# A change to a kernel

A Trainium2 kernel in raw Bass. Each change is traced through the code before it is run; then its result is given, and at the end why.

## The inputs

From the reference program:

~~~python
kernel_name = 'mk_sandwich_d1_jaxref_r8_b5ac5e'
~~~

The reference program's inputs, by name, type and shape:

~~~text
L0_attn_x: float32 [8, 256, 128]
L0_attn_Wq: float32 [128, 128]
L0_attn_bq: float32 [128]
L0_attn_Wk: float32 [128, 128]
L0_attn_bk: float32 [128]
L0_attn_Wv: float32 [128, 128]
L0_attn_bv: float32 [128]
L0_attn_q_conv: float32 [128, 4]
L0_attn_k_conv: float32 [128, 4]
L0_attn_v_conv: float32 [128, 4]
L0_attn_Wa: float32 [128, 16]
L0_attn_ba: float32 [16]
L0_attn_Wb: float32 [128, 16]
L0_attn_bb: float32 [16]
L0_attn_Wg: float32 [128, 128]
L0_attn_bg: float32 [128]
L0_attn_gn_scale: float32 [128]
L0_attn_gn_bias: float32 [128]
L0_attn_Wo: float32 [128, 128]
L0_attn_bo: float32 [128]
L0_ffn_norm_weight: float32 [128]
L0_ffn_router_weight: float32 [8, 128]
L0_ffn_gate_up_weight: float32 [8, 704, 128]
L0_ffn_down_weight: float32 [8, 128, 352]
L0_ffn_residual_alpha: float32 []
~~~

## The kernel

This version passes the check below. Parts that the changes do not touch are left out, as marked.

~~~python
import concourse.bass as bass
from concourse import mybir
from contextlib import ExitStack
F32 = mybir.dt.float32
I32 = mybir.dt.int32
BF16 = mybir.dt.bfloat16
ALU = mybir.AluOpType
ACT = mybir.ActivationFunctionType
AX = mybir.AxisListType
P = 128
B, S = 8, 256
H, D = 16, 8
NE, HID = 8, 352
C = 8
NH = 2
SH = S // NH
CH = SH // C
NC = S // C
T = B * S // P
G = 4
TG = T // G
N = TG * P
KW = 4
PAD = S + KW - 1
LN_EPS, GN_EPS, RMS_EPS, QK_EPS = 1e-5, 1e-5, 1e-6, 1e-6
HC = [(0, 128), (128, 128), (256, 96)]
NLOW = C * (C - 1) // 2
LOW = [sum(C - 1 - k for k in range(i)) for i in range(C)]
DB = 32
NB = S // DB
CB = DB // C
SLOTS = D + C
RING = 4
DL = D // 2
ROUND = 1.5 * 2 ** 23
NT = (B * S * 2 + NE * (P - 1)) // P
RG = 8
SLOTS_DVE = [1, 3, 5, 7, 8, 9, 10, 11, 12]
Q, K, V, AB = range(4)
ORDER = [(g, w) for h in range(NH) for g, w in (
    (2 * h, Q), (2 * h, K), (2 * h + 1, Q), (2 * h + 1, K), (2 * h, AB), (2 * h + 1, AB), (2 * h, V), (2 * h + 1, V))]
CONVOLVED = [p for p in ORDER if p[1] != AB]
def nth(p):
    return ORDER.index(p) + 1
def nth_convolved(p):
    return CONVOLVED.index(p) + 1
class Steps:
    def __init__(self, eng, sem):
        self.eng, self.sem, self.n = eng, sem, 0
    def step(self, ins):
        ins.then_inc(self.sem, 1)
        self.n = self.n + 1
    def link(self, ins):
        self.step(ins)
        self.eng.wait_ge(self.sem, self.n)
    def wait(self):
        self.eng.wait_ge(self.sem, self.n)
def group(g):
    return g // 2, TG * (g % 2)
def out_product(eng, slots, s, n, qn, states, us, aq_low, aq_diag, signal):
    dst = slots[:, s].rearrange("p (c r) d -> p r c d", r=C)
    c0, c1 = n * CB, (n + 1) * CB
    if s < D:
        eng.tensor_tensor(
            slots[:, s].rearrange("p (c r) d -> p c r d", r=C),
            states[:, c0:c1, :].rearrange("p c (d e) -> p c d e", d=D)[:, :, :, s].unsqueeze(2).broadcast_to([P, CB, C, D]),
            qn[:, n * DB:(n + 1) * DB, s:s + 1].rearrange("p (c r) a -> p c r a", r=C).broadcast_to([P, CB, C, D]),
            ALU.mult).then_inc(signal, 1)
        return
    i = s - D
    u = us[:, n * DB:(n + 1) * DB, :].rearrange("p (c r) d -> p r c d", r=C)
    eng.tensor_tensor(dst[:, i], u[:, i], aq_diag[:, i, c0:c1].unsqueeze(2).broadcast_to([P, CB, D]),
                      ALU.mult).then_inc(signal, 1)
    if i < C - 1:
        m = C - 1 - i
        eng.tensor_tensor(dst[:, i + 1:C], u[:, i:i + 1].broadcast_to([P, m, CB, D]),
                          aq_low[:, LOW[i]:LOW[i] + m, c0:c1].unsqueeze(3).broadcast_to([P, m, CB, D]),
                          ALU.mult).then_inc(signal, 1)
def products(s):
    return 2 if D <= s < SLOTS - 1 else 1
def build(nc, x, Wq, bq, Wk, bk, Wv, bv, q_conv, k_conv, v_conv, Wa, ba, Wb, bb, Wg, bg,
          gn_scale, gn_bias, Wo, bo, norm_w, router_t, gu_t, down_t, res_alpha, conv_rows, head_mask, batch_mask, out):
    ctx = ExitStack()
    with ctx:
        def sb(name, shape):
            return ctx.enter_context(nc.sbuf_tensor(name, shape, F32))
        def sem(name):
            return ctx.enter_context(nc.semaphore(name))
        qkv_d = nc.dram_tensor("qkv_scratch", [NH, 3, B, P, SH], F32, kind="Internal").ap()
        ab_d = nc.dram_tensor("ab_scratch", [NH, 2, B, H, SH], F32, kind="Internal").ap()
        o_d = nc.dram_tensor("o_scratch", [NB, B, P, DB], F32, kind="Internal").ap()
        nm_d = nc.dram_tensor("expert_inputs", [B * S, P], F32, kind="Internal").ap()
        y_d = nc.dram_tensor("expert_rows", [2 * B * S + NT * P, P], F32, kind="Internal").ap()
        w_proj = sb("w_proj", [P, 4, P])
        w_tap = sb("w_tap", [P, 3, KW, P])
        w_ab = sb("w_ab", [P, 2 * H])
        w_o = sb("w_o", [P, P])
# ... lines 98 to 106 left out
        zeros = sb("zeros", [P, P])
        ident = sb("ident", [P, P])
        h_mask = sb("h_mask", [P, P])
        b_mask = sb("b_mask", [P, B])
# ... lines 111 to 116 left out
        gateT = sb("gateT", [P, B, S])
        qs = sb("qs", [P, 2, 3, TG, P])
        ab_sb = sb("ab_sb", [2 * H, B, SH])
        raw = sb("raw", [P, NH, 3, D, SH])
        ab_bh = sb("ab_bh", [P, NH, 2, SH])
        kn = sb("kn", [P, S, D])
        qn = sb("qn", [P, S, D])
# ... lines 124 to 130 left out
        slots = slots_buf[:, 0:SLOTS * DB * D].rearrange("p (s t d) -> p s t d", s=SLOTS, t=DB)
        ss = sb("ss", [P, 2, SH])
        rn = sb("rn", [P, 2, SH])
        gram = sb("gram", [P, NLOW, CH])
        aq_low = sb("aq_low", [P, NLOW, NC])
        aq_diag = sb("aq_diag", [P, C, NC])
        dec = sb("dec", [P, NLOW, NC])
        gc = sb("gc", [P, C, NC])
        gc_neg = sb("gc_neg", [P, C, CH])
        tail = sb("tail", [P, C - 1, CH])
        stats = sb("stats", [P, T, 6])
        mv = sb("mv", [P, T, 2])
# ... lines 143 to 150 left out
        l_tri = ctx.enter_context(nc.sbuf_tensor("l_tri", [P, P], BF16))
        all_ones = sb("all_ones", [P, 2 * P])
        ones_16 = ctx.enter_context(nc.sbuf_tensor("ones_16", [P, P], BF16))
# ... lines 154 to 160 left out
        onehot = ctx.enter_context(nc.sbuf_tensor("onehot", [P, NE, T, 2], BF16))
# ... lines 162 to 166 left out
        tile_ei = ctx.enter_context(nc.sbuf_tensor("tile_ei", [P, NT + 1], I32))
        col_16 = ctx.enter_context(nc.sbuf_tensor("col_16", [P, P], BF16))
        in_column_16 = ctx.enter_context(nc.sbuf_tensor("in_column_16", [P, T, 2], BF16))
        tile_of_16 = ctx.enter_context(nc.sbuf_tensor("tile_of_16", [P, T, 2], BF16))
        row_of_16 = ctx.enter_context(nc.sbuf_tensor("row_of_16", [P, T, 2], BF16))
# ... lines 172 to 174 left out
        dest = ctx.enter_context(nc.sbuf_tensor("dest", [P, NT], I32))
        src = ctx.enter_context(nc.sbuf_tensor("src", [P, NT], I32))
# ... lines 177 to 182 left out
        QK = (NLOW + C) * CH * D
        square = slots_buf[:, QK:QK + 2 * D * SH]
        kk = ring[:, 0:NLOW * CH * D].rearrange("p (m c e) -> p m c e", m=NLOW, c=CH)
        TMP = (C - 1) * CH * D
        w_tmp, u_tmp = ring[:, 0:TMP], ring[:, TMP:2 * TMP]
        qk = slots_buf[:, 0:QK].rearrange("p (m c e) -> p m c e", m=NLOW + C, c=CH)
        og = qs[:, :, :, :, :].rearrange("p a w j t -> p (a w j t)")[:, 0:S * D].rearrange(
            "p (n d t) -> p n d t", n=NB, d=D)
        sq_dump = xn[:, :, :, :].rearrange("p a j t -> p a (j t)")
# ... lines 192 to 195 left out
        h_all = kn[:, :, :].rearrange("p t d -> p (t d)").rearrange("p (i f) -> p i f", i=T)
        nm = qs[:, :, :, :, :].rearrange("p a w j t -> p (a w j t)")[:, 0:T * P].rearrange("p (i f) -> p i f", i=T)
        nm_all = us[:, :, :].rearrange("p t d -> p (t d)").rearrange("p (i f) -> p i f", i=T)
        xnT = qn[:, :, :].rearrange("p t d -> p (t d)")
        GU = 2 * HID
        FT = 2 * T
# ... lines 202 to 216 left out
        banks = ctx.enter_context(nc.psum_tensor("banks", [P, 8, N], F32))
# ... lines 218 to 232 left out
        var_ready, rstd_ready = sem("var_ready"), sem("rstd_ready")
        xn_ready, xT_psum, xnT_ready = sem("xn_ready"), sem("xT_psum"), sem("xnT_ready")
        proj_psum, edge_ready, silu_ready = sem("proj_psum"), sem("edge_ready"), sem("silu_ready")
        gate_psum, gram_psum, kk_ready = sem("gate_psum"), sem("gram_psum"), sem("kk_ready")
        v_scaled, gram_used = sem("v_scaled"), sem("gram_used")
        gate_ready, ab_moved, ab_sig = sem("gate_ready"), sem("ab_moved"), sem("ab_sig")
        sq_ready, ss_ready, root_ready = sem("sq_ready"), sem("ss_ready"), sem("root_ready")
        kq_ready = sem("kq_ready")
        decay_ready, kd_ready, qg_ready = sem("decay_ready"), sem("kd_ready"), sem("qg_ready")
# ... lines 242 to 267 left out
        N_CONV, N_BIAS, N_EARLY, N_W = 4, 9, 3, 7
        x_v = x.rearrange("(b h p) f -> h p b f", h=NH, p=P)
        @block.sync
        def _(sp):
            for g in range(G):
# ... lines 273 to 278 left out
                if g == 1:
                    sp.dma_start(w_proj[:, 3, :], Wg).then_inc(w_early, 16)
                    sp.dma_start(w_ab[:, 0:H], Wa).then_inc(w_early, 16)
                    sp.dma_start(w_ab[:, H:2 * H], Wb).then_inc(w_early, 16)
            col = lambda v: v.rearrange("(p a) -> p a", a=1)
            sp.dma_start(gn_sb[:, 0:1], col(gn_scale)).then_inc(w_in, 16)
            sp.dma_start(gn_sb[:, 1:2], col(gn_bias)).then_inc(w_in, 16)
            sp.dma_start(w_o[:, :], Wo).then_inc(w_in, 16)
            sp.dma_start(normw_sb[:, :], col(norm_w)).then_inc(w_in, 16)
            sp.dma_start(w_router[:, :], router_t).then_inc(w_in, 16)
            sp.dma_start(bo_all[:, :], bo.partition_broadcast(P)).then_inc(w_in, 16)
            sp.dma_start(alpha_sb[:, :], res_alpha.partition_broadcast(P)).then_inc(w_in, 16)
            sp.dma_start(h_mask[:, :], head_mask).then_inc(row_in, 16)
            sp.dma_start(b_mask[:, :], batch_mask).then_inc(row_in, 16)
            for g, w in CONVOLVED:
                h, b0 = group(g)
                sp.wait_ge(silu_ready, nth_convolved((g, w)))
                signal = v_out if w == V else qk_out
                sp.dma_start(qkv_d[h, w, b0:b0 + TG].rearrange("b p t -> p b t"), qs[:, g % 2, w, :, :]
                             ).then_inc(signal[h], 16)
                if g % 2 and w == K:
                    sp.wait_ge(qk_out[h], 4 * 16)
                    for u in (Q, K):
                        sp.dma_start(raw[:, h, u, :, :], qkv_d[h, u].rearrange("b (h d) t -> (b h) d t", h=H)
                                     ).then_inc(raw_in[h], 16)
                if g % 2 and w == V:
                    sp.wait_ge(v_out[h], 2 * 16)
                    sp.dma_start(raw[:, h, 2, :, :], qkv_d[h, 2].rearrange("b (h d) t -> (b h) d t", h=H)
# ... lines 307 to 309 left out
            def back(n):
                sp.wait_ge(og_out[n], 16)
                sp.dma_start(gT[:, n], o_d[n].rearrange("b p t -> p b t")).then_inc(gT_in, 16)
# ... lines 313 to 327 left out
            for g in range(G):
                sp.dma_start(y_in[g], y_d[0:2 * B * S, :].rearrange("(i p k) f -> p i k f", p=P, k=2)[:, g * TG:(g + 1) * TG]
                             ).then_inc(y_back[g], 16)
            for g in range(G):
                if g < G - 1:
                    sp.wait_ge(result_ready, g + 1)
                else:
                    sp.wait_ge(last_result, 1)
                sp.dma_start(out.rearrange("(i p) f -> p i f", p=P)[:, g * TG:(g + 1) * TG, :],
                             x_all[:, g * TG:(g + 1) * TG, :]).then_inc(out_done, 16)
            sp.wait_ge(out_done, G * 16)
        @block.scalar
        def _(act):
            col = lambda v: v.rearrange("(p a) -> p a", a=1)
            for i, v in enumerate((q_conv, k_conv, v_conv)):
                act.dma_start(conv_w[:, i, :], v).then_inc(w_bias, 16)
            for i, v in enumerate((bq, bk, bv, bg)):
                act.dma_start(bias_qkvg[:, i:i + 1], col(v)).then_inc(w_bias, 16)
            act.dma_start(bias_ab[0:H, :], col(ba)).then_inc(w_bias, 16)
            act.dma_start(bias_ab[H:2 * H, :], col(bb)).then_inc(w_bias, 16)
            def squares(h):
                act.wait_ge(raw_in[h], 2 * 16)
                nc.scalar.activation(square, raw[:, h, 0:2].rearrange("p w d t -> p (w d t)"),
                                     ACT.Square).then_inc(sq_ready, 1)
                act.wait_ge(ss_ready, h + 1)
                if h:
                    act.wait_ge(kq_ready, 2 * h)
                nc.scalar.activation(rn[:, :, :].rearrange("p w t -> p (w t)"), banks[:, 3, 0:2 * SH] if h else
                                     ss[:, :, :].rearrange("p w t -> p (w t)"), ACT.Sqrt).then_inc(root_ready, 1)
            def move_aq(h):
                act.wait_ge(qk_psum, h + 1)
                nc.scalar.copy(aq_low[:, :, h * CH:(h + 1) * CH],
                               banks[:, 6, 0:NLOW * CH].rearrange("p (m c) -> p m c", m=NLOW)).then_inc(aq_moved, 1)
                nc.scalar.copy(aq_diag[:, :, h * CH:(h + 1) * CH],
                               banks[:, 7, 0:C * CH].rearrange("p (m c) -> p m c", m=C)).then_inc(aq_moved, 1)
            def pad(g):
                h, b0 = group(g)
                act.wait_ge(xT_psum, g + 1)
                nc.scalar.copy(x_pad[:, b0:b0 + TG, KW - 1 + h * SH:KW - 1 + (h + 1) * SH],
                               banks[:, 0, :].rearrange("p (b t) -> p b t", b=TG)).then_inc(xnT_ready, 1)
            pad(0)
            pad(1)
            act.wait_ge(biases_ready, 1)
            act.wait_ge(w_bias, N_BIAS * 16)
            for g, w in ORDER:
                h, b0 = group(g)
                if (g, w) in ((0, AB), (0, V)):
                    pad(2 if w == AB else 3)
                act.wait_ge(proj_psum, nth((g, w)))
                if w == AB:
                    if g == 2:
                        act.wait_ge(ab_out[0], 32)
                    nc.scalar.activation(ab_sb[:, b0:b0 + TG, :], banks[0:2 * H, 5, :].rearrange("p (b t) -> p b t", b=TG),
                                         ACT.Identity, bias=bias_ab[:, 0:1]).then_inc(ab_moved, 1)
                    if g % 2:
                        act.wait_ge(ab_moved, g + 1)
                        nc.scalar.activation(ab_sb[:, :, :], ab_sb[:, :, :], ACT.Sigmoid).then_inc(ab_sig, 1)
                        act.wait_ge(ab_sig, h + 1)
                        for k in range(2):
                            act.dma_start(ab_d[h, k].rearrange("b h t -> h b t"),
                                          ab_sb[k * H:(k + 1) * H, :, :]).then_inc(ab_out[h], 16)
                    continue
                if h:
                    act.wait_ge((v_out if w == V else qk_out)[0], (2 if w == V else 4) * 16)
                else:
                    act.wait_ge(edge_ready, nth_convolved((g, w)) * (KW - 1))
                nc.scalar.activation(qs[:, g % 2, w].rearrange("p j t -> p (j t)"), banks[:, 1 + w, :], ACT.Silu,
                                     bias=conv_b[:, w, KW - 1:KW]).then_inc(silu_ready, 1)
                if (g, w) in ((1, V), (3, V)):
                    squares(h)
            for g in range(G):
                h, b0 = group(g)
                act.wait_ge(gate_psum, g + 1)
                nc.scalar.activation(gateT[:, b0:b0 + TG, h * SH:(h + 1) * SH],
                                     banks[:, 4 + g % 2, :].rearrange("p (b t) -> p b t", b=TG), ACT.Silu,
                                     bias=bias_qkvg[:, 3:4]).then_inc(gate_ready, 1)
            for h in range(NH):
                move_aq(h)
            act.wait_ge(decay_ready, NH)
            act.wait_ge(u_ready, NH)
            with act.Fori(0, NC // (2 * RING)) as it:
                for k in range(2 * RING):
                    if k % RING == 0:
                        act.wait_ge(scan, it * (8 * 2 * RING) + (8 * max(k - RING, 0) + 2 if k else 1))
                        nc.scalar.copy(ws[:, k:k + RING, :, :, D].rearrange("p c r d -> p (c r) d"),
                                       us[:, bass.ds(it * (2 * RING * C) + k * C, RING * C), :]).then_inc(ring_ready, 1)
                    c = it * (2 * RING) + k
                    act.wait_ge(scan, it * (8 * 2 * RING) + (8 * k + 2))
                    nc.scalar.activation(outer[:, k % 2, :, C], states[:, bass.ds(c, 1), :].rearrange("p a n -> p (a n)"),
                                         ACT.Copy, scale=gc[:, C - 1, bass.ds(c, 1)]).then_inc(carry_ready, 1)
            for n in range(NB):
                act.wait_ge(slots_used, (n + 1) * SLOTS)
                nc.scalar.activation(og[:, n], banks[:, n, 0:DB * D].rearrange("p (t d) -> p d t", d=D),
                                     ACT.Copy, accum_out=gn_part[:, 0, n:n + 1]).then_inc(og_sum, 1)
                if n >= 2:
                    act.wait_ge(og_sq, n - 1)
                nc.scalar.activation(sq_dump[:, n % 2, 0:DB * D], banks[:, n, 0:DB * D], ACT.Square,
# ... lines 425 to 439 left out
            for g in range(G):
                act.wait_ge(xT_psum, G + g + 1)
                nc.scalar.activation(xnT[:, g * N:(g + 1) * N], banks[:, g, :], ACT.Copy,
                                     scale=normw_sb[:, 0:1]).then_inc(xnT_ready, 1)
            act.wait_ge(exp_in, 2)
            nc.scalar.activation(r_p[:, :, :], r_c[:, :, :], ACT.Exp).then_inc(exp_done, 1)
            nc.scalar.activation(r_s[:, 3, :], r_s[:, 2, :], ACT.Exp).then_inc(exp_done, 1)
            def rows(j, k, first=False):
                act.wait_ge(xgT_psum, j + 1)
                if not first:
                    act.wait_ge(gu_psum, j - 1)
                nc.scalar.activation(xgT[:, k, :], banks[:, 7 * k, 0:P], ACT.Copy,
                                     scale=normw_sb[:, 0:1]).then_inc(xgT_ready, 1)
            def gate(j, k, first=False):
                act.wait_ge(gu_psum, j + 1)
                if not first:
                    act.wait_ge(down_psum, j - 1)
                nc.scalar.activation(hidden[:, k, :], banks[:, 1 + k, 0:3 * P], ACT.Silu).then_inc(gate_done, 1)
            def result(j, k, sent_rows=None):
                act.wait_ge(down_psum, j + 1)
                if sent_rows is not None:
                    act.wait_ge(y_out[k], sent_rows)
                nc.scalar.copy(y_sb[:, k, :], banks[:, 5 + k, 0:P]).then_inc(y_sb_ready, 1)
# ... lines 463 to 471 left out
            with act.Fori(0, (NT - 5) // 2) as it:
                for k in (1, 0):
                    j = it * 2 + (3 if k else 4)
                    rows(j + 1, 1 - k)
                    gate(j, k)
# ... lines 477 to 490 left out
        def _(pool):
            own = Steps(pool, pool_s)
            gp = nc.gpsimd
            own.step(gp.memset(mhalf[:, :], -0.5))
            own.link(gp.memset(ident[:, :], 0.0))
            gp.affine_select(out=ident[:, :], in_=ident[:, :], compare_op=ALU.not_equal, fill=1.0, base=0,
                             pattern=[[-1, P]], channel_multiplier=1).then_inc(const_ready, 1)
            gp.memset(x_pad[:, :, 0:KW - 1], 0.0).then_inc(const_ready, 1)
            def root(n):
                pool.wait_ge(var_ready, n + 1)
                k = (n % G) * TG
                gp.tensor_tensor(rstd[:, k:k + TG], mv[:, k:k + TG, 1], mhalf[:, :], ALU.pow).then_inc(rstd_ready, 1)
# ... lines 503 to 527 left out
            for h in range(NH):
                c0, c1 = h * CH, (h + 1) * CH
                pool.wait_ge(ab_out[h], 32)
                pool.dma_start(ab_bh[:, h, :, :], ab_d[h].rearrange("k b h t -> (b h) k t")).then_inc(ab_in[h], 16)
                pool.wait_ge(ab_in[h], 16)
                al = ab_bh[:, h, 0, :].rearrange("p (c r) -> p r c", r=C)
                pool.wait_ge(v_in[h], 16)
                gp.tensor_tensor(us[:, h * SH:(h + 1) * SH, :].rearrange("p t d -> p d t"), raw[:, h, 2],
                                 ab_bh[:, h, 1:2, :].broadcast_to([P, D, SH]), ALU.mult).then_inc(v_scaled, 1)
                for i in range(C - 1):
                    own.step(gp.tensor_copy(dec[:, LOW[i], c0:c1], al[:, i + 1, :]))
                own.step(gp.tensor_copy(gc[:, 0, c0:c1], al[:, 0, :]))
                own.wait()
                for i in range(C - 3, -1, -1):
                    n = C - 2 - i
                    own.link(gp.tensor_tensor(dec[:, LOW[i] + 1:LOW[i] + 1 + n, c0:c1],
                                              dec[:, LOW[i + 1]:LOW[i + 1] + n, c0:c1],
                                              al[:, i + 1:i + 2, :].broadcast_to([P, n, CH]), ALU.mult))
                gp.tensor_tensor(gc[:, 1:C, c0:c1], dec[:, 0:C - 1, c0:c1],
                                 al[:, 0:1, :].broadcast_to([P, C - 1, CH]), ALU.mult).then_inc(decay_ready, 1)
                pool.wait_ge(kq_ready, 2 * (h + 1))
                if h:
                    pool.wait_ge(qk_psum, h)
                for i in range(C - 1):
                    n = C - 1 - i
                    gp.tensor_tensor(qk[:, LOW[i]:LOW[i] + n], q4[:, i + 1:C, c0:c1],
                                     k4[:, i:i + 1, c0:c1].broadcast_to([P, n, CH, D]), ALU.mult).then_inc(qk_ready, 1)
                gp.tensor_tensor(qk[:, NLOW:NLOW + C], q4[:, :, c0:c1], k4[:, :, c0:c1], ALU.mult).then_inc(qk_ready, 1)
                for i in range(C - 1):
                    own.step(gp.tensor_copy(tail[:, i, :], dec[:, LOW[i] + C - 2 - i, c0:c1]))
                own.wait()
                pool.wait_ge(qk_ready, C * (h + 1))
                pool.wait_ge(kk_ready, (C - 1) * (h + 1))
                gp.tensor_tensor(k4[:, 0:C - 1, c0:c1], k4[:, 0:C - 1, c0:c1],
                                 tail[:, :, :].unsqueeze(3).broadcast_to([P, C - 1, CH, D]), ALU.mult).then_inc(kd_ready, 1)
                gp.tensor_tensor(q4[:, :, c0:c1], q4[:, :, c0:c1],
                                 gc[:, :, c0:c1].unsqueeze(3).broadcast_to([P, C, CH, D]), ALU.mult).then_inc(qg_ready, 1)
                pool.wait_ge(kd_ready, h + 1)
            for h in range(NH):
                c0, c1 = h * CH, (h + 1) * CH
                pool.wait_ge(aq_moved, 2 * (h + 1))
                gp.tensor_tensor(aq_low[:, :, c0:c1], aq_low[:, :, c0:c1], dec[:, :, c0:c1], ALU.mult).then_inc(aq_ready, 1)
# ... lines 570 to 575 left out
            for n in range(NB):
                pool.wait_ge(scan, 8 * CB * (n + 1) + 2)
                for s in range(SLOTS):
                    if n == NB - 1 and s in SLOTS_DVE:
                        continue
                    if n:
# ... lines 582 to 624 left out
        def _(dve):
# ... lines 626 to 628 left out
            def moments(g, src):
                for j in range(TG):
                    own.step(v.bn_stats(stats[:, g * TG + j, :], src(j)))
                own.wait()
                for j in range(TG):
                    own.step(v.bn_aggr(mv[:, g * TG + j, :], stats[:, g * TG + j, :]))
                own.wait()
            def statistics(g, src):
                moments(g, src)
                k = slice(g * TG, (g + 1) * TG)
                v.tensor_scalar(mv[:, k, 1], mv[:, k, 1], LN_EPS, None, ALU.add).then_inc(var_ready, 1)
            def await_root():
                roots[0] += 1
                dve.wait_ge(rstd_ready, roots[0])
            def scale_shift(g):
                await_root()
                k = slice(g * TG, (g + 1) * TG)
                v.scalar_tensor_tensor(shift[:, k], mv[:, k, 0], -1.0, rstd[:, k], ALU.mult, ALU.mult).then_inc(shift_ready, 1)
# ... lines 647 to 650 left out
                v.tensor_scalar(xn[:, 0, j, :], x_bh[:, j, 0, :], mv[:, j, 0:1], rstd[:, j:j + 1],
                                ALU.subtract, ALU.mult).then_inc(xn_ready, 1)
            for w in range(3):
                dve.wait_ge(w_conv, N_CONV * 16)
                v.tensor_tensor(w_tap[:, w], w_proj[:, w:w + 1, :].broadcast_to([P, KW, P]), conv_r[:, w],
                                ALU.mult).then_inc(tap_ready, 1)
            dve.wait_ge(w_bias, N_BIAS * 16)
            for k in range(1, KW):
                own.link(v.tensor_tensor(conv_w[:, :, k], conv_w[:, :, k], conv_w[:, :, k - 1], ALU.add))
            v.tensor_tensor(conv_b[:, :, :], conv_w[:, :, :], bias_qkvg[:, 0:3].unsqueeze(2).broadcast_to([P, 3, KW]),
                            ALU.mult).then_inc(biases_ready, 1)
            dve.wait_ge(biases_ready, 1)
            def ln_in(g):
                h, b0 = group(g)
                k = g * TG
                dve.wait_ge(x_in[g], 16)
                statistics(g, lambda j: x_bh[:, b0 + j, h, :])
                await_root()
                if g >= 2:
                    dve.wait_ge(xT_psum, g - 1)
                for j in range(TG):
                    v.tensor_scalar(xn[:, g % 2, j, :], x_bh[:, b0 + j, h, :], mv[:, k + j, 0:1], rstd[:, k + j:k + j + 1],
                                    ALU.subtract, ALU.mult).then_inc(xn_ready, 1)
            def edges(g, which):
                for w in which:
                    dve.wait_ge(proj_psum, nth((g, w)))
                    for t in range(KW - 1):
                        col = banks[:, 1 + w, :].rearrange("p (b t) -> p b t", b=TG)[:, :, t]
                        v.tensor_scalar(col, col, conv_b[:, w, KW - 2 - t:KW - 1 - t], None,
                                        ALU.subtract).then_inc(edge_ready, 1)
            ln_in(1)
            edges(0, (Q, K))
            ln_in(2)
            edges(1, (Q, K))
            ln_in(3)
            edges(0, (V,))
            edges(1, (V,))
            k4 = kn[:, :, :].rearrange("p (c r) e -> p r c e", r=C)
            w4 = wx[:, :, :].rearrange("p (c r) e -> p r c e", r=C)
            u4 = us[:, :, :].rearrange("p (c r) e -> p r c e", r=C)
            for h in range(NH):
                c0, c1 = h * CH, (h + 1) * CH
                t0, t1 = h * SH, (h + 1) * SH
                if h == 0:
                    dve.wait_ge(sq_ready, 1)
                    v.tensor_reduce(ss[:, :, :], square.rearrange("p (w d t) -> p w t d", w=2, d=D),
                                    AX.X, ALU.add).then_inc(ss_ready, 1)
                dve.wait_ge(root_ready, h + 1)
                own.link(v.tensor_scalar(rn[:, :, :], rn[:, :, :], QK_EPS, None, ALU.add))
                own.link(v.reciprocal(rn[:, :, :], rn[:, :, :]))
                def normed(w, dst):
                    v.tensor_tensor(dst[:, t0:t1, :].rearrange("p t d -> p d t"), raw[:, h, w],
                                    rn[:, w:w + 1, :].broadcast_to([P, D, SH]), ALU.mult).then_inc(kq_ready, 1)
                normed(1, kn)
                dve.wait_ge(kq_ready, 2 * h + 1)
                dve.wait_ge(ab_in[h], 16)
                be = ab_bh[:, h, 1, :]
                own.link(v.tensor_tensor(wx[:, t0:t1, :], kn[:, t0:t1, :], be.unsqueeze(2).broadcast_to([P, SH, D]), ALU.mult))
                for i in (*range(1, C - 1), 0):
                    n = C - 1 - i
                    v.tensor_tensor(kk[:, LOW[i]:LOW[i] + n], w4[:, i + 1:C, c0:c1],
                                    k4[:, i:i + 1, c0:c1].broadcast_to([P, n, CH, D]), ALU.mult).then_inc(kk_ready, 1)
                dve.wait_ge(kk_ready, (C - 1) * (h + 1))
                own.step(v.tensor_reduce(gram[:, 0:C - 1, :], kk[:, 0:C - 1], AX.X, ALU.add))
                normed(0, qn)
                dve.wait_ge(decay_ready, h + 1)
                own.step(v.tensor_scalar(gc_neg[:, :, :], gc[:, :, c0:c1], -1.0, None, ALU.mult))
                own.wait()
                own.step(v.tensor_tensor(w4[:, :, c0:c1], w4[:, :, c0:c1],
                                         gc_neg[:, :, :].unsqueeze(3).broadcast_to([P, C, CH, D]), ALU.mult))
                own.step(v.tensor_tensor(gram[:, 0:C - 1, :], gram[:, 0:C - 1, :], dec[:, 0:C - 1, c0:c1], ALU.mult))
                dve.wait_ge(gram_psum, h + 1)
                v.tensor_tensor(gram[:, C - 1:NLOW, :],
                                banks[:, 0, (C - 1) * CH:NLOW * CH].rearrange("p (m c) -> p m c", c=CH),
                                dec[:, C - 1:NLOW, c0:c1], ALU.mult).then_inc(gram_used, 1)
                dve.wait_ge(gram_used, h + 1)
                own.wait()
                dve.wait_ge(v_scaled, h + 1)
                for i in range(C - 1):
                    n = C - 1 - i
                    m = gram[:, LOW[i]:LOW[i] + n, :].unsqueeze(3).broadcast_to([P, n, CH, D])
                    tw = w_tmp[:, 0:n * CH * D].rearrange("p (r c e) -> p r c e", r=n, c=CH)
                    tu = u_tmp[:, 0:n * CH * D].rearrange("p (r c e) -> p r c e", r=n, c=CH)
                    own.step(v.tensor_tensor(tw, m, w4[:, i:i + 1, c0:c1].broadcast_to([P, n, CH, D]), ALU.mult))
                    own.step(v.tensor_tensor(tu, m, u4[:, i:i + 1, c0:c1].broadcast_to([P, n, CH, D]), ALU.mult))
                    dve.wait_ge(vec, own.n - 1)
                    own.step(v.tensor_tensor(w4[:, i + 1:C, c0:c1], w4[:, i + 1:C, c0:c1], tw, ALU.subtract))
                    dve.wait_ge(vec, own.n - 1)
                    ins = v.tensor_tensor(u4[:, i + 1:C, c0:c1], u4[:, i + 1:C, c0:c1], tu, ALU.subtract)
                    if i < C - 2:
                        own.link(ins)
                    else:
                        ins.then_inc(u_ready, 1)
                own.wait()
                dve.wait_ge(u_ready, h + 1)
# ... lines 746 to 899 left out
            def expert(j):
                return dve.value_load(tile_ei[0:1, bass.ds(j, 1)], min_val=0, max_val=NE - 1)
            dve.wait_ge(rows_psum, 1)
            v.tensor_copy(dest_f[:, :], banks[:, 7, 0:NT]).then_inc(number_ready, 1)
# ... lines 904 to 914 left out
            def copy_gu(j, k, e):
                v.tensor_scalar(gu_cur[:, k, :], gu_w[:, bass.ds(e, 1), :].rearrange("p a n -> p (a n)"), 1.0, None,
                                ALU.mult).then_inc(gu_cur_ready, 1)
            def copy_down(j, k, e):
                v.tensor_scalar(down_cur[:, k].rearrange("p j n -> p (j n)"),
                                down_w[:, bass.ds(e, 1)].rearrange("p a j n -> p (a j n)"), 1.0, None,
                                ALU.mult).then_inc(down_cur_ready, 1)
            def hide(j, k):
                dve.wait_ge(gate_done, j + 1)
                v.tensor_tensor(hidden[:, k, :], hidden[:, k, :], banks[:, 3 + k, 0:3 * P], ALU.mult).then_inc(hid_ready, 1)
# ... lines 925 to 968 left out
                statistics(g, lambda j: h_all[:, g * TG + j, :])
                if g:
                    scale_shift(g - 1)
            scale_shift(G - 1)
            tl = slice((G - 1) * TG, T)
            dve.wait_ge(ln_ready, 2 * G * TG)
            v.tensor_tensor(x_all[:, tl, :], x_all[:, tl, :], nm_all[:, tl, :], ALU.add).then_inc(last_result, 1)
        @block.tensor
        def _(pe):
            mm = nc.tensor.matmul
            pe.wait_ge(const_ready, 2)
            def transpose(g):
                pe.wait_ge(xn_ready, (g + 1) * TG)
                if g:
                    pe.wait_ge(xnT_ready, g)
                for j in range(TG):
                    ins = nc.tensor.transpose(banks[:, 0, j * P:(j + 1) * P], xn[:, g % 2, j, :], ident[:, :])
                ins.then_inc(xT_psum, 1)
            def sum_qk(h):
                pe.wait_ge(qk_ready, C * (h + 1))
                if h:
                    pe.wait_ge(aq_moved, 2 * h)
                for m0, m1, bank in ((0, NLOW, 6), (NLOW, NLOW + C, 7)):
                    for e in range(D):
                        ins = mm(banks[:, bank, 0:(m1 - m0) * CH], ident[:, :], qk[:, m0:m1, :, e],
                                 start=(e == 0), stop=(e == D - 1))
                ins.then_inc(qk_psum, 1)
            transpose(0)
            for g, w in ORDER:
                h, b0 = group(g)
                if (g, w) in ((0, K), (0, AB), (0, V)):
                    transpose({K: 1, AB: 2, V: 3}[w])
                pe.wait_ge(xnT_ready, g + 1)
                if w == AB:
                    if g == 0:
                        pe.wait_ge(w_early, N_EARLY * 16)
                    else:
                        pe.wait_ge(ab_moved, g)
                    mm(banks[0:2 * H, 5, :], w_ab[:, :], x_pad[:, b0:b0 + TG, KW - 1 + h * SH:KW - 1 + (h + 1) * SH],
                       start=True, stop=True).then_inc(proj_psum, 1)
                    continue
                pe.wait_ge(tap_ready, w + 1)
                before = [p for p in CONVOLVED[:CONVOLVED.index((g, w))] if p[1] == w]
                if before:
                    pe.wait_ge(silu_ready, nth_convolved(before[-1]))
                for k in range(KW):
                    ins = mm(banks[:, 1 + w, :], w_tap[:, w, k, :],
                             x_pad[:, b0:b0 + TG, k + h * SH:k + (h + 1) * SH], start=(k == 0), stop=(k == KW - 1))
                ins.then_inc(proj_psum, 1)
            def sum_gram(h):
                for i0, i1 in ((1, 2), (2, 3), (3, C - 1)):
                    pe.wait_ge(kk_ready, h * (C - 1) + i1 - 1)
                    m0, m1 = LOW[i0], LOW[i1 - 1] + C - i1
                    for e in range(D):
                        ins = mm(banks[:, 0, m0 * CH:m1 * CH], ident[:, :], kk[:, m0:m1, :, e],
                                 start=(e == 0), stop=(e == D - 1))
                ins.then_inc(gram_psum, 1)
            pe.wait_ge(xnT_ready, G)
            sum_gram(0)
            pe.wait_ge(sq_ready, NH)
            pe.wait_ge(silu_ready, 3 * G)
            for d in range(D):
                ins = mm(banks[:, 3, 0:2 * SH], ident[:, :],
                         square.rearrange("p (w d t) -> p w d t", w=2, d=D)[:, :, d, :], start=(d == 0), stop=(d == D - 1))
            ins.then_inc(ss_ready, 1)
            for g in range(G):
                h, b0 = group(g)
                if g < 2:
                    pe.wait_ge(ab_moved, G)
                else:
                    pe.wait_ge(gate_ready, g - 1)
                mm(banks[:, 4 + g % 2, :], w_proj[:, 3, :],
                   x_pad[:, b0:b0 + TG, KW - 1 + h * SH:KW - 1 + (h + 1) * SH], start=True, stop=True).then_inc(gate_psum, 1)
            sum_qk(0)
            pe.wait_ge(gram_used, 1)
            sum_gram(1)
            sum_qk(1)
            pe.wait_ge(silu_ready, 3 * G)
            pe.wait_ge(xnT_ready, G)
            pe.wait_ge(gate_ready, G)
            pe.wait_ge(ab_moved, G)
            pe.wait_ge(aq_moved, 2 * NH)
            pe.wait_ge(gram_used, NH)
            pe.wait_ge(root_ready, NH)
            by_pool, by_dve = 0, 0
            for n in range(NB):
                for s in range(SLOTS):
                    if n == NB - 1 and s in SLOTS_DVE:
                        by_dve += products(s)
                        pe.wait_ge(slots_dve, by_dve)
                    else:
                        by_pool += products(s)
                        pe.wait_ge(slots_pool, by_pool)
                    mm(banks[:, n, 0:DB * D], ident[:, :], slots[:, s].rearrange("p t d -> p (t d)"),
                       start=(s == 0), stop=(s == SLOTS - 1)).then_inc(slots_used, 1)
            pe.wait_ge(gn_ready, 2)
            pe.wait_ge(gate_ready, G)
            mm(banks[:, 4, 0:2 * B], h_mask[:, :], gn_rhs[:, :, :].rearrange("p k b -> p (k b)"),
               start=True, stop=True).then_inc(gn_psum, 1)
            pe.wait_ge(ab_moved, G)
            pe.wait_ge(aq_moved, 2 * NH)
            pe.wait_ge(gn_coef, 2)
            pe.wait_ge(w_in, N_W * 16)
            for g in range(G):
                for j in range(TG):
                    i = g * TG + j
                    pe.wait_ge(y_ready, i // NH + 1)
                    dst = banks[:, 4 + g, j * P:(j + 1) * P]
                    ins = mm(dst, yT[:, i // NH, (i % NH) * P:(i % NH + 1) * P], w_o[:, :], start=True, stop=True)
                ins.then_inc(wo_psum, 1)
            for g in range(G + 1):
                if g < G:
                    pe.wait_ge(xn_ready, (G + g + 1) * TG)
                    for j in range(TG):
                        ins = nc.tensor.transpose(banks[:, g, j * P:(j + 1) * P], nm[:, g * TG + j, :], ident[:, :])
                    ins.then_inc(xT_psum, 1)
                if g:
                    pe.wait_ge(xnT_ready, G + g)
                    for i in range((g - 1) * TG, g * TG):
                        ins = mm(banks[:, 4, i * NE:(i + 1) * NE], xnT[:, i * P:(i + 1) * P], w_router[:, :],
                                 start=True, stop=True)
            ins.then_inc(logit_psum, 1)
            pe.wait_ge(onehot_ready, 2)
            pe.wait_ge(const_ready, 7)
            oh = onehot[:, :, :, :].rearrange("p e i k -> p (e i k)")
            mm(banks[:, 5, 0:2 * P], l_tri[:, :], oh, start=True, stop=True)
            mm(banks[:, 6, 0:2 * P], ones_16[:, :], oh, start=True, stop=True).then_inc(rank_psum, 1)
            pe.wait_ge(exp_in, 1)
            for k in range(2):
                for bank in (1 + k, 3 + k):
                    mm(banks[:, bank, 0:3 * P], zeros[:, :], ident[:, 0:1].broadcast_to([P, 3 * P]), start=True, stop=True)
            pe.wait_ge(tile_hot_ready, 1)
            pe.wait_ge(numbers_ready, 1)
            for c in range(FT):
                if c % (FT // 4) == 0:
                    pe.wait_ge(row_hot_ready, c // (FT // 4) + 1)
                ins = mm(banks[:, 7, 0:2 * NT], row_hot[:, c, :], tile_hot[:, c].rearrange("p w t -> p (w t)"),
                         start=(c == 0), stop=(c == FT - 1))
            ins.then_inc(rows_psum, 1)
            def turn(j, k, slot, loads, first=False):
                pe.wait_ge(xg_in[slot], loads)
                if not first:
                    pe.wait_ge(xgT_ready, j - 1)
                nc.tensor.transpose(banks[:, 7 * k, 0:P], xg[:, slot, :], ident[:, :]).then_inc(xgT_psum, 1)
            def gate_up(j, k, first=False):
                pe.wait_ge(gu_cur_ready, j + 1)
                pe.wait_ge(xgT_ready, j + 1)
                if not first:
                    pe.wait_ge(hid_ready, j - 1)
                rhs = xgT[:, k, :]
                for bank, at in ((1 + k, 0), (3 + k, HID)):
                    for q, (h0, m) in enumerate(HC):
                        ins = mm(banks[0:m, bank, q * P:(q + 1) * P], gu_cur[:, k, at + h0:at + h0 + m], rhs,
                                 start=True, stop=True)
                ins.then_inc(gu_psum, 1)
            def down(j, k, first=False):
                pe.wait_ge(down_cur_ready, j + 1)
                pe.wait_ge(hid_ready, j + 1)
                if not first:
                    pe.wait_ge(y_sb_ready, j - 1)
                for q, (_, m) in enumerate(HC):
                    ins = mm(banks[:, 5 + k, 0:P], hidden[0:m, k, q * P:(q + 1) * P], down_cur[0:m, k, q, :],
                             start=(q == 0), stop=(q == 2))
                ins.then_inc(down_psum, 1)
            pe.wait_ge(number_ready, 2)
            turn(0, 0, 0, 16, True)
# ... lines 1135 to 1154 left out
_INS = ['L0_attn_x', 'L0_attn_Wq', 'L0_attn_bq', 'L0_attn_Wk', 'L0_attn_bk', 'L0_attn_Wv', 'L0_attn_bv',
# ... lines 1156 to 1159 left out
def kernel(**inputs):
# ... lines 1161 to 1172 left out
    for name in _INS:
        a = _np.ascontiguousarray(laid[name])
        arrays[f"in_{name}_dram"] = a
        args.append(nc.dram_tensor(f"in_{name}_dram", a.shape, _mybir.dt.from_np(a.dtype), kind="ExternalInput").ap())
# ... lines 1177 to 1181 left out
    for name, a in masks.items():
        arrays[f"in_{name}_dram"] = a
        args.append(nc.dram_tensor(f"in_{name}_dram", a.shape, _mybir.dt.from_np(a.dtype), kind="ExternalInput").ap())
    res = nc.dram_tensor("out_0_dram", (B * S, P), F32, kind="ExternalOutput").ap()
    build(nc, *args, res)
    r = _run(nc, [arrays], core_ids=[0])
    return r.results[0]["out_0_dram"].reshape(B, S, P)
~~~

## The check

Each version is built for the chip and then run in the instruction-level simulator with its race detector on. The run must end, and the outputs must be finite and agree with the reference within bounds. A version can fail by a data race, a semaphore race, a deadlock, NaN or inf, wrong values, a read of memory that it has not written, or a refusal by the build. The simulator fills memory that was never written with NaN and refuses most reads of bytes that still belong to an earlier tile.

## Change 1, to the kernel above

~~~diff
--- before.py
+++ after.py
@@ -42,6 +42,8 @@
 CONVOLVED = [p for p in ORDER if p[1] != AB]
 def nth(p):
     return ORDER.index(p) + 1
+def bank_of(g, w):
+    return 6 if w == V and g % 2 else 1 + w
 def nth_convolved(p):
     return CONVOLVED.index(p) + 1
 class Steps:
@@ -373,6 +375,8 @@
                 h, b0 = group(g)
                 if (g, w) in ((0, AB), (0, V)):
                     pad(2 if w == AB else 3)
+                if g % 2 == 0 and w == V:
+                    squares(h)
                 act.wait_ge(proj_psum, nth((g, w)))
                 if w == AB:
                     if g == 2:
@@ -391,10 +395,8 @@
                     act.wait_ge((v_out if w == V else qk_out)[0], (2 if w == V else 4) * 16)
                 else:
                     act.wait_ge(edge_ready, nth_convolved((g, w)) * (KW - 1))
-                nc.scalar.activation(qs[:, g % 2, w].rearrange("p j t -> p (j t)"), banks[:, 1 + w, :], ACT.Silu,
+                nc.scalar.activation(qs[:, g % 2, w].rearrange("p j t -> p (j t)"), banks[:, bank_of(g, w), :], ACT.Silu,
                                      bias=conv_b[:, w, KW - 1:KW]).then_inc(silu_ready, 1)
-                if (g, w) in ((1, V), (3, V)):
-                    squares(h)
             for g in range(G):
                 h, b0 = group(g)
                 act.wait_ge(gate_psum, g + 1)
@@ -675,7 +677,7 @@
                 for w in which:
                     dve.wait_ge(proj_psum, nth((g, w)))
                     for t in range(KW - 1):
-                        col = banks[:, 1 + w, :].rearrange("p (b t) -> p b t", b=TG)[:, :, t]
+                        col = banks[:, bank_of(g, w), :].rearrange("p (b t) -> p b t", b=TG)[:, :, t]
                         v.tensor_scalar(col, col, conv_b[:, w, KW - 2 - t:KW - 1 - t], None,
                                         ALU.subtract).then_inc(edge_ready, 1)
             ln_in(1)
@@ -993,11 +995,22 @@
                         ins = mm(banks[:, bank, 0:(m1 - m0) * CH], ident[:, :], qk[:, m0:m1, :, e],
                                  start=(e == 0), stop=(e == D - 1))
                 ins.then_inc(qk_psum, 1)
+            def sum_gram(h):
+                for i0, i1 in ((1, 2), (2, 3), (3, C - 1)):
+                    pe.wait_ge(kk_ready, h * (C - 1) + i1 - 1)
+                    m0, m1 = LOW[i0], LOW[i1 - 1] + C - i1
+                    for e in range(D):
+                        ins = mm(banks[:, 0, m0 * CH:m1 * CH], ident[:, :], kk[:, m0:m1, :, e],
+                                 start=(e == 0), stop=(e == D - 1))
+                ins.then_inc(gram_psum, 1)
             transpose(0)
             for g, w in ORDER:
                 h, b0 = group(g)
                 if (g, w) in ((0, K), (0, AB), (0, V)):
                     transpose({K: 1, AB: 2, V: 3}[w])
+                if (g, w) == (2, V):
+                    pe.wait_ge(xnT_ready, G)
+                    sum_gram(0)
                 pe.wait_ge(xnT_ready, g + 1)
                 if w == AB:
                     if g == 0:
@@ -1008,23 +1021,13 @@
                        start=True, stop=True).then_inc(proj_psum, 1)
                     continue
                 pe.wait_ge(tap_ready, w + 1)
-                before = [p for p in CONVOLVED[:CONVOLVED.index((g, w))] if p[1] == w]
+                before = [p for p in CONVOLVED[:CONVOLVED.index((g, w))] if bank_of(*p) == bank_of(g, w)]
                 if before:
                     pe.wait_ge(silu_ready, nth_convolved(before[-1]))
                 for k in range(KW):
-                    ins = mm(banks[:, 1 + w, :], w_tap[:, w, k, :],
+                    ins = mm(banks[:, bank_of(g, w), :], w_tap[:, w, k, :],
                              x_pad[:, b0:b0 + TG, k + h * SH:k + (h + 1) * SH], start=(k == 0), stop=(k == KW - 1))
                 ins.then_inc(proj_psum, 1)
-            def sum_gram(h):
-                for i0, i1 in ((1, 2), (2, 3), (3, C - 1)):
-                    pe.wait_ge(kk_ready, h * (C - 1) + i1 - 1)
-                    m0, m1 = LOW[i0], LOW[i1 - 1] + C - i1
-                    for e in range(D):
-                        ins = mm(banks[:, 0, m0 * CH:m1 * CH], ident[:, :], kk[:, m0:m1, :, e],
-                                 start=(e == 0), stop=(e == D - 1))
-                ins.then_inc(gram_psum, 1)
-            pe.wait_ge(xnT_ready, G)
-            sum_gram(0)
             pe.wait_ge(sq_ready, NH)
             pe.wait_ge(silu_ready, 3 * G)
             for d in range(D):
~~~

### Trace

1. The diff, hunk by hunk.
 - `bank_of(g, w)`: bank 6 for V of odd groups, else `1 + w`.
 - Scalar loop: `squares(h)` is called when `g % 2 == 0 and w == V`, before `act.wait_ge(proj_psum, ...)`. It touches `raw`, `square`, `rn`, `raw_in`, `sq_ready`, `ss_ready`, `root_ready` and, for h = 0, `ss`, for h = 1, `kq_ready` and bank 3.
 - Silu reads `banks[:, bank_of(g, w), :]`, and the old `squares(h)` call after Silu of (1,V) and (3,V) is removed.
 - `edges`: the corrected columns lie in `bank_of(g, w)`.
 - Tensor: `sum_gram` is defined earlier, and `sum_gram(0)` runs just before the (2,V) projection instead of after the loop (bank 0, `kk_ready`, `gram_psum`).
 - Tensor: the convolution writes `bank_of(g, w)`, and `before` selects earlier entries of the same bank.

2. The order by hand. ORDER is 1 (0,Q), 2 (0,K), 3 (1,Q), 4 (1,K), 5 (0,AB), 6 (1,AB), 7 (0,V), 8 (1,V), 9 (2,Q), 10 (2,K), 11 (3,Q), 12 (3,K), 13 (2,AB), 14 (3,AB), 15 (2,V), 16 (3,V). CONVOLVED numbers are Q/K of h = 0 as 1 to 4, (0,V) 5, (1,V) 6, Q/K of h = 1 as 7 to 10, (2,V) 11, (3,V) 12.

3. Bank 6 as a new V bank. Does (1,V) overwrite something live? Its `before` list is empty, since no earlier entry has bank 6. The bank's other printed users are `sum_qk` and the later rank matmul. `sum_qk(0)` follows `pe.wait_ge(silu_ready, 3 * G)` on the tensor queue, so both V reads of bank 6 would be complete by then. (3,V) waits on `silu_ready` 6, the Silu of (1,V). Shape `[P, N]` of a bank is unchanged. (2,V) in bank 3 waits on `silu_ready` 5. Both waits name the last reader of the bank.

4. Edge corrections. For (0,V), vector waits `proj_psum` 7 and rewrites bank 3; for (1,V) it waits 8 and rewrites bank 6. Scalar waits `edge_ready` 15 and 18 before the two Silus. Vector issues Q,K of g 0, Q,K of g 1, V of 0, V of 1, which is CONVOLVED order, so the counts name the right columns. Tensor, vector and scalar may be active in banks 3 and 6 together, and those are different banks, which the Trainium skill's PSUM page allows.

5. First call of `squares`, at (0,V), h = 0. `pad(3)` comes before it, so transpose(3) and `xnT_ready` 4 do not hang on it. It waits `raw_in[0] >= 32`. Sync reaches those loads after (1,K): `qk_out[0] >= 64` needs Silus 1 to 4, all already issued by scalar. So this wait is met.
 Next it waits `ss_ready >= 1`. That comes from vector's `tensor_reduce`, behind `edges(0, (V,))` and `edges(1, (V,))`, which need `proj_psum` 7 and 8. Can tensor produce 8 while scalar is parked here before Silu (0,V)? With the old shared bank 3, (1,V) would have waited on Silu 5; with bank 6 its `before` is empty, so it does not. Tensor also needs `xnT_ready` 2 and `tap_ready` 3, which are there. Vector then passes `sq_ready` 1, reduces, and gives `ss_ready` = 1. Scalar writes `rn` and `root_ready` = 1. No cycle at h = 0.

6. The moved `sum_gram(0)`. It waits `xnT_ready` 4 and `kk_ready` 1, 2 and 6. Vector gives those after `root_ready` 1 and `ab_in[0]`, which pool loads after scalar's `ab_out[0]` of (1,AB). None needs (2,V). Bank 0's last reader before that is `pad(3)`, covered by `pe.wait_ge(xnT_ready, G)`. The definition stands before its first use. This closes.

7. A middle trip: (2,Q) to (3,AB). Scalar's Silus 7 to 10 need `proj_psum` 9 to 12 and `qk_out[0]` 64. Tensor issues these after waits on Silus 3, 4, 7 and 8. (2,AB) needs `ab_out[0]` 32. All run; after (3,K) `silu_ready` can reach 10 once scalar issued (0,V) and (1,V) as well, which it did after step 5.

8. Second call of `squares`, at (2,V), h = 1. It waits `raw_in[1] >= 32`: sync passes Silus 5 to 10, then `qk_out[1] >= 64`, and loads. Met. The Square overwrites `square`; the h = 0 reader finished, because scalar itself waited `ss_ready >= 1`. `sq_ready` becomes 2.
 Then comes `act.wait_ge(ss_ready, h + 1)`, that is 2. Who gives the second increment? Vector's reduce stands under `if h == 0`, so it gives only one. The other is tensor's, after the ORDER loop:
 `pe.wait_ge(sq_ready, NH)`
 `pe.wait_ge(silu_ready, 3 * G)`
 then the eight matmuls into bank 3 with `ins.then_inc(ss_ready, 1)`.

9. What is `silu_ready` at that moment? 3 * G = 12, one increment per convolved Silu. Scalar has issued Silus 1 to 10. Silu 11 (2,V) and Silu 12 (3,V) come after the `squares(1)` call in the same scalar stream: in trip 15 the call precedes both `act.wait_ge(proj_psum, 15)` and the Silu. So the count stays at 10.
 Could tensor be stopped earlier instead? (2,V) needs Silu 5 and `sum_gram(0)`; (3,V) needs Silu 6. Tensor issues both and then stops at `silu_ready >= 12`.

10. Is there a way out? The scalar wait is in program order on its own stream, so nothing after it is issued. No other printed `then_inc(ss_ready, ...)` or `then_inc(silu_ready, ...)` exists; the omitted vector lines 746 to 899 follow the h loop, whose h = 1 trip waits `root_ready` 2, itself behind scalar's blocked wait. Omitted scalar lines lie after the loop. In the version before the change, `squares(1)` stood after Silu 12, so tensor's wait for 12 had been satisfied; the move turned it into a cycle. Scalar waits for tensor's `ss_ready` 2, and tensor waits for scalar's `silu_ready` 12.

11. The rest, briefly. Lifting the first call to (0,V) is served by the new bank; no equal provision was made for the second call's tensor wait. No data race was found in the new accesses on the way to the stop.

12. Weighing. The cycle is certain on every schedule, since it rests on two in-order streams and fixed counts (10 against 12). Banks 0, 3 and 6 close. The forecast is that the run stops with scalar at `ss_ready >= 2` and tensor at `silu_ready >= 12`, a deadlock.

Verdict before the run: it deadlocks (chance of passing: 2 in 100).

### Result

The version deadlocked.

~~~text
DeadlockException: Deadlock detected!
simulate(): machine quiescent with 55 timeline(s) still parked — deadlock:
  core 0 I-101: parked on SemWait { wait: SyncWait { sync_type: semaphore, id: 146, ant_name: Some("silu_ready"), wait_mode: sem_ge_imm, wait_value: Some(11), wait_reg: None }, receive_overhead_ns: 0 }
  core 0 I-1592: parked on SemWait { wait: SyncWait { sync_type: semaphore, id: 157, ant_name: Some("root_ready"), wait_mode: sem_ge_imm, wait_value: Some(2), wait_reg: None }, receive_overhead_ns: 7 }
  core 0 I-243: parked on SemWait { wait: SyncWait { sync_type: semaphore, id: 156, ant_name: Some("ss_ready"), wait_mode: sem_ge_imm, wait_value: Some(2), wait_reg: None }, receive_overhead_ns: 4 }
  core 0 I-2969: parked on SemWait { wait: SyncWait { sync_type: semaphore, id: 146, ant_name: Some("silu_ready"), wait_mode: sem_ge_imm, wait_value: Some(12), wait_reg: None }, receive_overhead_ns: 29 }
[cut]
~~~

## Trying a fix

Steps 8 to 10 found this: I-243 parks at `ss_ready` 2 and I-2969 at `silu_ready` 12; I-101 (`silu_ready` 11) and I-1592 (`root_ready` 2) follow; the message is cut. Repair: sum before that Silu wait, in a bank free of Silus 11 and 12.

~~~diff
--- before.py
+++ after.py
@@ -355,5 +355,5 @@
                 if h:
                     act.wait_ge(kq_ready, 2 * h)
-                nc.scalar.activation(rn[:, :, :].rearrange("p w t -> p (w t)"), banks[:, 3, 0:2 * SH] if h else
+                nc.scalar.activation(rn[:, :, :].rearrange("p w t -> p (w t)"), banks[:, 7, 0:2 * SH] if h else
                                      ss[:, :, :].rearrange("p w t -> p (w t)"), ACT.Sqrt).then_inc(root_ready, 1)
             def move_aq(h):
@@ -1030,9 +1030,10 @@
                 ins.then_inc(proj_psum, 1)
             pe.wait_ge(sq_ready, NH)
-            pe.wait_ge(silu_ready, 3 * G)
             for d in range(D):
-                ins = mm(banks[:, 3, 0:2 * SH], ident[:, :],
+                ins = mm(banks[:, 7, 0:2 * SH], ident[:, :],
                          square.rearrange("p (w d t) -> p w d t", w=2, d=D)[:, :, d, :], start=(d == 0), stop=(d == D - 1))
             ins.then_inc(ss_ready, 1)
+            pe.wait_ge(silu_ready, 3 * G)
+            pe.wait_ge(root_ready, NH)
             for g in range(G):
                 h, b0 = group(g)
~~~

Tensor reaches the sum after needing only Silus 5 and 6, so `ss_ready` 2 no longer depends on Silu 12. Bank 7 has no earlier printed user and holds 256 of 512 columns. The later waits protect bank 6 from `sum_qk(0)` before Silu 12, and bank 7 before the `Sqrt` has read it; `root_ready` 2 needs only `ss_ready` 2 and `kq_ready` 2. The remaining risk is a left-out use of bank 7 or a hidden race. Chance of passing: 88 in 100.

The patched version passed the check.

The run confirms that the check's deadlock is gone and that bank 7 can hold the sum here; the patched version was not run on a chip. The fault is cured and the whole change kept. Not "only Silus 5 and 6": tensor also waits for Silus up to 8 before the sum. The wait on `silu_ready` 12, which implies the one on `root_ready`, also holds back the first two gate matmuls, which touch neither bank 6 nor bank 7; moving both waits to just ahead of `sum_qk(0)` would leave these two free. No run tested it alone.

## Why change 1 failed

The rule comes from the code: an in-order stream cannot reach increments that stand behind its own unmet wait. Before the change, `squares(1)` followed the last Silu, so the twelve increments that tensor waits for all stood ahead of scalar's wait for the sum. That same wait kept the sum off bank 3 while (2,V) was live, which is why removing it alone would not do. A chip would hang too (not run).

The trace in hindsight. Steps 8 to 10 decided it and hold, with 10 against 12.

Step 3 is false in "The bank's other printed users are `sum_qk` and the later rank matmul": bank 6 is also used by the output sum at n = 6 of 8, by `banks[:, 4 + g, ...]` at g = 2, and by `banks[:, 5 + k, ...]` at k = 1. These stand after the `silu_ready` 12 wait on tensor, in the failing version and in the patched version, so the closure holds.

Step 10's remark that the omitted vector lines "follow the h loop" is a guess about left-out lines; the message does not show where they stand, but it settles what rests on it: no left-out increment met either wait, since both stayed parked.

Step 11's absence of data races agrees with the deadlocked run, which reported none on the way to the stop but could not settle the accesses behind it. The patched version passed with the race detector on, which bears it out for the accesses as patched.

To carry over. When a wait for another engine's result is moved earlier in an in-order stream, list every wait ahead of that result on the other engine and check that none needs, directly or through a third engine, an increment that the first stream issues only after the moved wait.
